# A change to a kernel

A Trainium2 kernel in raw Bass. Each change is traced through the code before it is run; then its result is given, and at the end why.

## The inputs

From the reference program:

~~~python
kernel_name = 'mk_gnn_resnorm_d1_gnn_r8_40db97'
~~~

The reference program's inputs, by name, type and shape:

~~~text
x: float32 [6250, 128]
src: int32 [100000]
dst: int32 [100000]
edge_type_8: int32 [100000]
node_type_8: int32 [6250]
L0_gnn_w_comp_k: float32 [8, 4]
L0_gnn_w_basis_k: float32 [4, 16384]
L0_gnn_w_comp_q: float32 [8, 4]
L0_gnn_w_basis_q: float32 [4, 16384]
L0_gnn_w_comp_v: float32 [8, 4]
L0_gnn_w_basis_v: float32 [4, 16384]
L0_gnn_w_comp_a: float32 [8, 4]
L0_gnn_w_basis_a: float32 [4, 16384]
L0_gnn_relation_pri: float32 [8, 8]
L0_gnn_relation_att: float32 [8, 8, 16, 16]
L0_gnn_relation_msg: float32 [8, 8, 16, 16]
L0_gnn_loop_weight: float32 [128, 128]
L0_gnn_bias: float32 [128]
~~~

## The kernel

This version passes the check below. Parts that the changes do not touch are left out, as marked.

~~~python
import concourse.bass as bass
from concourse import mybir
from contextlib import ExitStack
def graph_transformer_layer(
    nc: bass.Bass,
    x: bass.AP,
    src: bass.AP,
    dst: bass.AP,
    edge_type: bass.AP,
    node_type: bass.AP,
    comp_k: bass.AP,
    basis_k: bass.AP,
# ... lines 13 to 24 left out
):
    f32, i32, bf16 = mybir.dt.float32, mybir.dt.int32, mybir.dt.bfloat16
    ALU, ACT, AX = mybir.AluOpType, mybir.ActivationFunctionType, mybir.AxisListType
    P = 128
    N, D = x.shape
    E = src.shape[0]
    T, H, DK, _ = rel_att.shape
    NB = comp_k.shape[1]
# ... lines 33 to 35 left out
    BLOCKS = -(-N // P)
    NP = BLOCKS * P
    CB = 7
    CHUNKS = BLOCKS // CB
    CN = CB * P
    HALF = CN // 2
    assert CHUNKS * CB == BLOCKS and CN % 2 == 0 and HALF <= 512
    G = 32
    NBATCH = G // 4
    IL = 16
    IH = G // IL
    TROWS = 112
    TPR = 7
    TILES = TROWS * TPR
# ... lines 50 to 52 left out
    assert -(-E // P) <= TILES and TILES + BLOCKS - 1 <= P * TPR
    GROUPS = -(-(TILES + BLOCKS - 1) // G)
    IPR = 7
    ITEMS = P * IPR
    assert GROUPS * G <= ITEMS and GROUPS % 2 == 0
    W = D + H
    RW = 32
# ... lines 60 to 62 left out
    WORK = 4 * P + 2 * 4 * P + 2 * 4 * D + WR * 4 * W + 2 * IH * P + 3 * IH * P
    table = nc.dram_tensor("table", [NP * T, 2 * D], f32, kind="Internal").ap()
    tile_rows = nc.dram_tensor("tile_rows", [TILES, 3 * P], i32, kind="Internal").ap()
# ... lines 66 to 71 stand in the diff
        def sb(name, shape, dt=f32):
            return ctx.enter_context(nc.sbuf_tensor(name, shape, dt))
        def pb(name):
            return ctx.enter_context(nc.psum_tensor(name, [P, 512], f32))
        def sem(name):
            return ctx.enter_context(nc.semaphore(name))
        ident = sb("ident", [P, P])
        ones = sb("ones", [1, P])
        lane = sb("lane", [P, P])
        item_no = sb("item_no", [P, IPR])
        type_no = sb("type_no", [96, 1])
        Ba = sb("Ba", [P, NB, D])
        Wl = sb("Wl", [P, D])
        bias_ones = sb("bias_ones", [96, D // 2 + P // 2])
        bias3 = bias_ones[:, 0:D // 2].bitcast(bf16)
        ones3 = bias_ones[:, D // 2:D // 2 + P // 2].bitcast(bf16)
        q_all = sb("q_all", [P, BLOCKS * D])
        agg = sb("agg", [P, BLOCKS * W])
        ca = sb("ca", [P, BLOCKS * NB])
        neg_lane = sb("neg_lane", [P, ITEMS])
        rows_idx = sb("rows_idx", [P, ITEMS], i32)
        iblk = sb("iblk", [1, ITEMS], i32)
        carries = sb("carries", [1, ITEMS])
        carry = sb("carry", [1, 3 * ITEMS], bf16)
        car = carry[:, :].rearrange("p (k i) -> p k i", k=3)
        kv = sb("kv", [P, 2 * G * 2 * D])
        onehot = sb("onehot", [P, 2 * G * P])
        work = sb("work", [P, WORK])
        seg = sb("seg", [P, 2 * (IH * P + 1)])
        rows8 = sb("rows8", [1, 3 * H * G])
        end_run = sb("end_run", [1, 2 * H * G + 2])
        end_out = sb("end_out", [1, 2 * H * G])
# ... lines 104 to 109 stand in the diff
                self.tensor, self.size, self.at = tensor, size, at
            def take(self, n, rows=P):
                self.at += n
                assert self.at <= self.size
                return self.tensor[0:rows, self.at - n:self.at]
# ... lines 115 to 124 left out
        x_in = [s1.take(CN) for _ in range(2)]
        xT = s1.take(CN)
# ... lines 127 to 130 left out
        ntype = [w1.take(CN, 96).bitcast(i32) for _ in range(2)]
        is_type = [w1.take(CN // 2, 96).bitcast(bf16) for _ in range(2)]
# ... lines 133 to 143 left out
        coef_kv = h1.take(BLOCKS * 2 * NB)
# ... lines 145 to 152 left out
        coef_q = Space(onehot, 2 * G * P, at=2 * G * P - BLOCKS * NB).take(BLOCKS * NB)
        assert h1.at <= 2 * G * P - BLOCKS * NB
        a0 = Space(agg, BLOCKS * W)
# ... lines 156 to 166 left out
        hq = Space(onehot, 2 * G * P - BLOCKS * NB, at=G * P)
        Bq = hq.take(NB * D)
        x_q = [hq.take(CN) for _ in range(2)]
# ... lines 170 to 176 stand in the diff
        rden = s3.take(CB * H).rearrange("p (c h) -> p c h", c=CB)
        factor = [s3.take(NB * CB * H).rearrange("p (b c h) -> p b c h", b=NB, c=CB) for _ in range(2)]
        stats = s3.take(CB * 6).rearrange("p (c k) -> p c k", c=CB)
        mv = s3.take(CB * 2).rearrange("p (c k) -> p c k", c=CB)
        rstd = s3.take(CB)
        shift = s3.take(CB)
        eps = s3.take(1)
        h3 = Space(onehot, 2 * G * P)
        anb = [h3.take(NB * CN).rearrange("p (b n) -> p b n", b=NB) for _ in range(2)]
        PB = [pb(f"pb{i}") for i in range(8)]
        s_const = sem("s_const")
        s_bases_loaded = sem("s_bases_loaded")
        s_last_weights_loaded = sem("s_last_weights_loaded")
        s_comp_loaded = sem("s_comp_loaded")
        s_relations_loaded = sem("s_relations_loaded")
        s_setup = sem("s_setup")
# ... lines 193 to 233 left out
        s_gathered = [[sem(f"s_gathered{r}_{b}") for b in range(NBATCH)] for r in range(2)]
# ... lines 235 to 247 left out
        s_maxima = sem("s_maxima")
        s_weights = sem("s_weights")
        s_rise = sem("s_rise")
# ... lines 251 to 266 stand in the diff
        s_deviation = sem("s_deviation")
        s_inverse_deviation = sem("s_inverse_deviation")
        s_shift = sem("s_shift")
# ... lines 270 to 273 left out
        XU = ((0, 4), (4, CB))
        def slot_uses(slot):
            return len(range(slot, BLOCKS, SLOTS))
        def copied(n):
            return n * RG + (RG if n < BLOCKS - 1 else 2)
# ... lines 279 to 282 left out
        TILES_AT, STARTS_AT, BIAS_AT, QUERIES_AT = 4, 8, 24, BLOCKS - 4
        COLUMNS_AT = [12, 13, 15, 16, 18, 19, 20]
        ITEMS_AT = [34, 35, 37, 38]
# ... lines 286 to 292 stand in the diff
        LAST_SBANKS = [4, 5, 0, 2, 3]
        FIRST_PART = 3
        SPLIT = 4
        WEIGHS = [[], [], [0, 1], [2], [3], [4], [5, 6], [7]]
        wave_of = {b: (w[0], w[-1]) for w in WEIGHS for b in w}
        STAGE0 = 5
        QBANK = [4, 5, 6, 7, 0, 1, 3]
        QGROUPS = [(0, 2), (2, 4), (4, CB)]
# ... lines 301 to 306 stand in the diff
            if known(base) and base * per + k <= 0:
                return
            engine.wait_ge(s, base * per + k)
        def hold(engine):
            engine.wait_ge(s_const, 8)
# ... lines 312 to 314 left out
        def _(dve):
            n = [0]
            def did(ins, name=None):
                n[0] += 1
                ins.then_inc(s_setup, 1)
                if name:
                    mark[name] = n[0]
                dve.wait_ge(s_setup, n[0])
# ... lines 323 to 328 left out
            did(v.memset(pad_rows[:, 0:P], NP - 1))
# ... lines 330 to 344 left out
            def terms(n):
# ... lines 346 to 348 left out
                for b in range(NB):
                    if b % 2 == 0:
                        dve.wait_ge(s_projected, n * 2 + b // 2 + 1)
                    for kind in range(2):
# ... lines 353 to 357 left out
                        else:
                            dve.wait_ge(s_terms, n * TERMS + 2 * (b - 1) + kind + 1)
# ... lines 360 to 393 left out
            def bias_terms():
                dve.wait_ge(s_last_weights_loaded, 16 * 5)
# ... lines 396 to 402 left out
                    did(v.tensor_copy(bias3[32 * k:32 * k + 32, :], bias_p[32 * k:32 * k + 32, k, :]), "bias")
# ... lines 404 to 442 left out
            last = BLOCKS - 1
            for g in range(2, RG):
                dve.wait_ge(s_table_product, last * RG + g + 1)
                after(dve, s_table_stored[last % SLOTS], last // SLOTS, 16, 0)
                v.tensor_copy(stage_of(last, g), bank_of(g)).then_inc(s_table_split, 1)
            def combine(ch):
                for c0, c1 in QGROUPS:
                    for b in range(1, NB):
                        for c in range(c0, c1):
                            if b == 1:
                                dve.wait_ge(s_q_first, ch * CB + c + 1)
                            else:
                                dve.wait_ge(s_q_terms, (ch * CB + c0) * (NB - 1) + (b - 2) * (c1 - c0) + c - c0 + 1)
# ... lines 456 to 465 left out
            def products(g, par, use, b):
                dve.wait_ge(s_gathered[par][b], use * 64 + 64)
# ... lines 468 to 480 left out
            L = IH * P
# ... lines 482 to 487 left out
            def maxima(g, par, use):
# ... lines 489 to 498 left out
                def scans():
                    dve.wait_ge(s_segments[par], (use + 1) * 16 * IH)
# ... lines 501 to 574 left out
            def adding(g, halves, banks=SBANKS):
# ... lines 576 to 579 left out
                def add(i):
# ... lines 581 to 584 left out
                    v.tensor_tensor(a, a, PB[banks[i // 2 % len(banks)]][:, (i % 2) * 256:(i % 2) * 256 + W],
                                    ALU.add).then_inc(s_added, 1)
# ... lines 587 to 652 left out
            dve.wait_ge(s_added, GROUPS * G)
# ... lines 654 to 657 left out
            def products3(ch, par):
                ag = agg[:, bass.ds(ch * (CB * W), CB * W)].rearrange("p (c w) -> p c w", c=CB)
                chained(v.tensor_scalar(rden, ag[:, :, D:W], 1e-30, None, ALU.max), s_factors, ch * V3, 1)
                chained(v.reciprocal(rden, rden), s_factors, ch * V3, 2)
                cab = ca[:, bass.ds(ch * (CB * NB), CB * NB)].rearrange("p (c b) -> p b c", b=NB)
# ... lines 663 to 666 left out
                for c0, c1 in ((0, FIRST_PART), (FIRST_PART, CB)) if known(ch) and ch == 0 else ((0, CB),):
                    for b in range(NB):
                        pr = v.tensor_tensor(anb[par][:, b, c0 * D:c1 * D].rearrange("p (c h k) -> p c h k", c=c1 - c0, h=H),
                                             ag[:, c0:c1, 0:D].rearrange("p c (h k) -> p c h k", h=H),
                                             factor[par][:, b, c0:c1].unsqueeze(3).broadcast_to([P, c1 - c0, H, DK]),
                                             ALU.mult)
                    pr.then_inc(s_products_made, 1)
# ... lines 674 to 680 stand in the diff
                    dve.wait_ge(s_residual, ch * 2 + h + 1)
                    for c in range(c0, c1):
                        v.bn_stats(stats[:, c, :], y[par][:, c * D:(c + 1) * D]).then_inc(s_stats, 1)
# ... lines 684 to 699 left out
            def stage3(ch, par, first=False, final=False):
                if not final:
                    products3(ch + 1, 1 - par)
                if not first:
                    normalise(ch - 1, 1 - par)
                residual(ch, par)
            products3(0, 0)
            stage3(0, 0, first=True)
            stage3(1, 1)
            with dve.Fori(1, CHUNKS // 2) as it:
                stage3(it * 2, 0)
# ... lines 711 to 714 left out
        def _(sp):
# ... lines 716 to 724 left out
            def types_chunk(ch):
                if ch < 2:
                    sp.wait_ge(s_setup, mark[f"types_zero{ch}"])
# ... lines 728 to 734 left out
            sp.wait_ge(s_setup, mark["comp_zero"])
# ... lines 736 to 739 left out
            for kind, w in enumerate((basis_k, basis_v)):
                sp.dma_start(Bkv[:, :, kind, :], w.rearrange("b (i o) -> i b o", o=D)).then_inc(s_bases_loaded, 16)
            sp.wait_ge(s_setup, mark["rel_zero"])
# ... lines 743 to 749 left out
            def x_again(ch, par):
                after(sp, s_x_again_turned, ch - 1, CB, 0)
                hold(sp)
                rest = N - (CHUNKS - 1) * CN - (CB - 1) * P if known(ch) and ch == CHUNKS - 1 else P
                xi = x_q[par].rearrange("p (c d) -> p c d", c=CB)
                sp.dma_start(xi[:, 0:CB - 1, :],
                             x[bass.ds(ch * CN, (CB - 1) * P), :].rearrange("(c p) d -> p c d", p=P))\
                    .then_inc(s_x_again[par], 16)
                sp.dma_start(xi[0:rest, CB - 1, :], x[bass.ds(ch * CN + (CB - 1) * P, rest), :])\
                    .then_inc(s_x_again[par], 16)
            def indices(g, par):
                after(sp, s_scores, g - 2, NBATCH, NBATCH)
                hold(sp)
                sp.dma_start(idx_now[par][:, :], rows_idx[:, bass.ds(g * G, G)]).then_inc(s_indices[par], 16)
            def segments(g, par):
                after(sp, s_maxima, g - 2, MX, MX_TOP)
                hold(sp)
                seg3 = seg[:, par * (IH * P + 1):par * (IH * P + 1) + IH * P]\
                    .rearrange("p (i e) -> p i e", i=IH)
                for i in range(IH):
# ... lines 770 to 775 stand in the diff
                             basis_q.rearrange("b (i o) -> i b o", o=D)).then_inc(s_q_bases, 16)
                x_again(0, 0)
                x_again(1, 1)
                sp.wait_ge(s_items_copied, 2 * IPR)
                indices(0, 0)
                indices(1, 1)
            for n in range(BLOCKS):
                ch = n // CB + 2
                if n % CB == 2 and ch < CHUNKS:
# ... lines 785 to 788 left out
                if n == BLOCKS - 1:
# ... lines 790 to 793 left out
            segments(0, 0)
            segments(1, 1)
            assert CHUNKS % 2 == 1
            with sp.Fori(1, CHUNKS // 2) as it:
# ... lines 798 to 808 stand in the diff
            def load(ch, par):
                after(sp, s_residual, ch - 1, 2, 0)
                hold(sp)
                last = known(ch) and ch == CHUNKS - 1
                n = CB - 1 if last else CB
                xc = x3[par].rearrange("p (c d) -> p c d", c=CB)
                sp.dma_start(xc[:, 0:n, :],
                             x[bass.ds(ch * CN, n * P), :].rearrange("(c p) d -> p c d", p=P))\
# ... lines 817 to 822 stand in the diff
                last = known(ch) and ch == CHUNKS - 1
                n = CB - 1 if last else CB
                oc = yo.rearrange("p (c d) -> p c d", c=CB)
                sp.dma_start(out[bass.ds(ch * CN, n * P), :].rearrange("(c p) d -> p c d", p=P),
                             oc[:, 0:n, :]).then_inc(s_stored, 16)
                if last:
                    sp.dma_start(out[whole * P:N, :], oc[0:rest, n, :]).then_inc(s_stored, 16)
            assert CHUNKS % 2 == 1
            load(0, 0)
            load(1, 1)
            with sp.Fori(0, CHUNKS // 2 - 1) as it:
                load(it * 2 + 2, 0)
                store(it * 2)
                load(it * 2 + 3, 1)
                store(it * 2 + 1)
            load(CHUNKS - 1, 0)
            for ch in range(CHUNKS - 3, CHUNKS):
                store(ch)
            sp.wait_ge(s_stored, 16 * (CHUNKS + 1))
        @block.gpsimd
        def _(pool):
            g_ = nc.gpsimd
            g_.memset(ident[:, :], 0.0).then_inc(s_const, 1)
# ... lines 846 to 865 left out
            pool.wait_ge(s_setup, mark["pad"])
# ... lines 867 to 878 left out
            pool.dma_start(Ba[:, :, :], basis_a.rearrange("b (i o) -> i b o", o=D)).then_inc(s_last_weights_loaded, 16)
            pool.dma_start(Wl[:, :], loop_w).then_inc(s_last_weights_loaded, 16)
            for k in range(3):
                pool.dma_start(bias_in[32 * k:32 * k + 1, :], bias.rearrange("(a d) -> a d", a=1))\
                    .then_inc(s_last_weights_loaded, 16)
            pool.wait_ge(s_setup, mark["tiles"])
# ... lines 885 to 895 left out
            for k in range(IPR):
                pair = pairs[k % 2]
# ... lines 898 to 902 left out
            pool.wait_ge(s_setup, mark["item_tile"])
# ... lines 904 to 907 left out
            pool.wait_ge(s_setup, mark["item_block"])
# ... lines 909 to 932 left out
            last = ITEMS - 1
# ... lines 934 to 974 left out
        def _(act):
            a_ = nc.scalar
            act.wait_ge(s_setup, mark["comp_zero"])
# ... lines 978 to 980 left out
            act.wait_ge(s_setup, mark["rel_zero"])
# ... lines 982 to 989 left out
            def copy_x(ch, u):
                c0, c1 = XU[u]
                act.wait_ge(s_x_turned, ch * 2 + u + 1)
                after(act, s_projected, (ch - 1) * CB + c1, 2, 0)
                a_.activation(xT[:, c0 * P:c1 * P], PB[0][:, 0:(c1 - c0) * P], ACT.Copy).then_inc(s_xT_copied, 1)
# ... lines 995 to 1007 left out
            def copy_table(n, g):
                act.wait_ge(s_table_product, n * RG + g + 1)
                after(act, s_table_stored[n % SLOTS], n // SLOTS, 16, 0)
                a_.activation(stage_of(n, g), bank_of(g), ACT.Copy).then_inc(s_table_copied, 1)
# ... lines 1012 to 1028 left out
            def copy_again(ch, u):
                c0, c1 = 4 * u, min(4 * u + 4, CB)
                act.wait_ge(s_x_again_turned, ch * CB + c1)
# ... lines 1032 to 1034 left out
            def query_first(ch, final=False):
                for c in range(CB):
                    act.wait_ge(s_q_product, ch * CB + c + 1)
                    hold(act)
                    a_.activation(q_all[:, bass.ds((ch * CB + c) * D, D)], PB[QBANK[c]][:, 0:D], ACT.Copy,
                                  scale=coef_q[:, bass.ds((ch * CB + c) * NB, 1)]).then_inc(s_q_first, 1)
                    if not final and c in (3, CB - 1):
                        copy_again(ch + 1, c // 4)
            def first_hot(b):
                after(act, s_one_hot, b, 1, 0)
                hold(act)
                for u in range(4):
                    square = a_.activation(sq[:, u, :], lane[:, :], ACT.Square,
                                           bias=neg_lane[:, bass.ds(b * 4 + u, 1)])
# ... lines 1049 to 1051 left out
                a_.activation(onehot[:, bass.ds(b * (4 * P), 4 * P)], sq[:, :, :].rearrange("p u e -> p (u e)"),
                              ACT.Relu, bias=1.0, scale=-1.0).then_inc(s_one_hot, 1)
            assert CHUNKS <= NBATCH
            act.wait_ge(s_table_product, BLOCKS * RG)
            act.wait_ge(s_items_copied, 2 * IPR)
            act.wait_ge(s_stage0, STAGE0)
            act.wait_ge(s_coef_copied, CHUNKS)
# ... lines 1059 to 1068 left out
            def one_hot(g, par, b):
                after(act, s_one_hot, g, NBATCH, b)
                hold(act)
                for u in range(4):
                    square = a_.activation(sq[:, u, :], lane[:, :], ACT.Square,
                                           bias=neg_lane[:, bass.ds(g * G + b * 4 + u, 1)])
# ... lines 1075 to 1078 left out
                a_.activation(onehot[:, o:o + 4 * P], sq[:, :, :].rearrange("p u e -> p (u e)"), ACT.Relu,
                              bias=1.0, scale=-1.0).then_inc(s_one_hot, 1)
            def evacuate(g, b):
                act.wait_ge(s_one_hot_turned, g * NBATCH + b + 1)
                after(act, s_edge_queries, g, NBATCH, b - 1)
                a_.activation(spread[:, b % 2, :, :].rearrange("p u e -> p (u e)"), PB[0][:, :], ACT.Copy)\
                    .then_inc(s_spread_copied, 1)
            def carry_terms(g):
                after(act, s_maxima, g - 1, MX, MX_CARRY)
                hold(act)
                for k in range(3):
                    a_.activation(rows8[:, k * H * G:(k + 1) * H * G].rearrange("p (h i) -> p h i", h=H),
                                  car[:, k, bass.ds(g * G, G)].unsqueeze(1).broadcast_to([1, H, G]),
                                  ACT.Copy).then_inc(s_carry_terms, 1)
            def exponentials(g, b):
                if b == 0:
                    act.wait_ge(s_maxima, g * MX + MX_DIFF)
                if b == wave_of[b][0]:
                    after(act, s_weighted, g, NBATCH, b)
                    hold(act)
                after(act, s_item_sums, g, 2 * NBATCH, 2 * (b - WR) + 2)
                hold(act)
# ... lines 1101 to 1103 left out
                a_.activation(weights_of(b), d, ACT.Exp)
                a_.activation(wv[:, b % WR, :, D:W], d, ACT.Exp).then_inc(s_weights, 1)
            def rise_exp(g):
# ... lines 1107 to 1112 stand in the diff
                        carry_terms(g - 1)
                    if prev and s == 2:
                        exponentials(g - 1, 0)
                        exponentials(g - 1, 1)
                        rise_exp(g - 1)
                    elif prev:
# ... lines 1119 to 1122 left out
                    elif not final:
                        evacuate(g + 1, s + 2 - NBATCH)
                    if s + 3 < NBATCH:
                        if not (known(g) and g == 0):
# ... lines 1127 to 1132 stand in the diff
            group(0, 0, False)
            group(1, 1, True)
            with act.Fori(1, GROUPS // 2 - 1) as it:
                group(it * 2, 0, True)
                group(it * 2 + 1, 1, True)
# ... lines 1138 to 1155 stand in the diff
                k = (par * CB + c) % 2
                a_.activation(anT[:, k, :, :].rearrange("p b n -> p (b n)"), PB[k][:, :], ACT.Copy)\
                    .then_inc(s_products_copied, 1)
            def deviation(ch):
                act.wait_ge(s_mean_var, ch * CB + CB)
                a_.activation(rstd, mv[:, :, 1], ACT.Sqrt, bias=eps[:, 0:1]).then_inc(s_deviation, 1)
            def stage3(ch, par, first=False, final=False):
                for c in range(1, CB):
# ... lines 1164 to 1171 stand in the diff
            stage3(0, 0, first=True)
            stage3(1, 1)
            with act.Fori(1, CHUNKS // 2) as it:
                stage3(it * 2, 0)
                stage3(it * 2 + 1, 1)
            stage3(CHUNKS - 1, 0, final=True)
            deviation(CHUNKS - 1)
            act.wait_ge(s_shift, 1)
            act.wait_ge(s_stored, (CHUNKS - 1) * 16)
            for c in range(SPLIT, CB):
                a_.activation(yo[:, c * D:(c + 1) * D], y[0][:, c * D:(c + 1) * D], ACT.Identity,
                              bias=shift[:, c:c + 1], scale=rstd[:, c:c + 1]).then_inc(s_normalised, 1)
        @block.tensor
        def _(pe):
            t_ = nc.tensor
            def turn_x(ch, u):
# ... lines 1188 to 1190 left out
                c0, c1 = XU[u]
                for c in range(c0, c1):
                    mm = t_.transpose(PB[0][:, (c - c0) * P:(c - c0 + 1) * P], x_in[ch % 2][:, c * D:(c + 1) * D],
                                      ident[:, :])
                mm.then_inc(s_x_turned, 1)
                bank0.append((s_xT_copied, ch * 2 + u + 1))
            def coefficients(ch):
# ... lines 1198 to 1201 left out
                for c in range(CB):
                    mm = t_.matmul(bank[:, c * 4 * NB:(c + 1) * 4 * NB], is_type[ch % 2][:, c * P:(c + 1) * P],
                                   comp_s, start=True, stop=True)
                mm.then_inc(s_coef_product, 1)
                if ch > 0:
                    bank0.append((s_coef_copied, ch + 1))
            def turn_items(i):
# ... lines 1209 to 1212 left out
                for k in range(k0, k1):
                    t_.transpose(PB[0][:, (k - k0) * P:(k - k0 + 1) * P], (lanes, srcf)[a][:, k, :],
                                 ident[:, :]).then_inc(s_items_turned, 1)
# ... lines 1216 to 1228 left out
            def turn_kv(n):
                pe.wait_ge(s_terms, n * TERMS + TERMS)
                after(pe, s_kvT_copied, n, 1, 0)
                for kind in range(2):
                    mm = t_.transpose(PB[1][:, kind * P:(kind + 1) * P], kvn[:, n % 2, kind, :], ident[:, :])
                mm.then_inc(s_kv_turned, 1)
            def table_rows(n):
                pe.wait_ge(s_kvT_copied, n + 1)
                for kind, rel in enumerate((att, msg)):
                    for g in range(RG):
# ... lines 1239 to 1241 left out
                        mm = t_.matmul(PB[4 + g][:, kind * T * RW:(kind + 1) * T * RW], kvT[r, n % 2, kind, :],
                                       rel[r, :], start=True, stop=True)
                        if kind == 1:
                            mm.then_inc(s_table_product, 1)
            pe.wait_ge(s_const, 8)
            turn_x(0, 0)
            pe.wait_ge(s_setup, mark["comp"])
            coefficients(0)
            pe.wait_ge(s_bases_loaded, 16 * 2)
            for n in range(BLOCKS + 2):
# ... lines 1252 to 1267 left out
                if n == 2:
                    pe.wait_ge(s_setup, mark["att"])
# ... lines 1270 to 1272 left out
            def turn_again(ch, par, use, u):
                pe.wait_ge(s_x_again[par], (use + 1) * 32)
                after(pe, s_x_again_copied, ch, 2, u)
                for c in range(4 * u, min(4 * u + 4, CB)):
                    t_.transpose(PB[2][:, c % 4 * P:(c % 4 + 1) * P], x_q[par][:, c * D:(c + 1) * D],
                                 ident[:, :]).then_inc(s_x_again_turned, 1)
# ... lines 1279 to 1288 left out
            pe.wait_ge(s_coef_copied, CHUNKS)
            pe.wait_ge(s_table_copied, copied(BLOCKS - 1))
# ... lines 1291 to 1297 left out
            with pe.Fori(1, CHUNKS // 2) as it:
                query_products(it * 2, 0, it)
                query_products(it * 2 + 1, 1, it + 1)
            query_products(CHUNKS - 1, 0)
            pe.wait_ge(s_q_terms, BLOCKS * (NB - 1))
            pe.wait_ge(s_item_blocks, 32)
            L = IH * P
            HG = H * G
            def turn(g, par, b):
                pe.wait_ge(s_one_hot, g * NBATCH + b + 1)
                after(pe, s_spread_copied, g, NBATCH, b)
                for u in range(4):
                    o = (par * G + b * 4 + u) * P
                    mm = t_.transpose(PB[0][:, u * P:(u + 1) * P], onehot[:, o:o + P], ident[:, :])
                mm.then_inc(s_one_hot_turned, 1)
            def queries(g, b):
                blks = nc.values_load_multi_w_load_instructions(
                    iblk[0:1, bass.ds(g * G + b * 4, 4)], engines=(pe.engine,), min_val=0,
                    max_val=BLOCKS - 1, skip_runtime_bounds_check_because="clamped when written")[1]
                pe.wait_ge(s_spread_copied, g * NBATCH + b + 1)
                after(pe, s_products, g, NBATCH, b - 1)
                for u in range(4):
                    mm = t_.matmul(PB[2 + b % 2][:, u * D:(u + 1) * D], spread[:, b % 2, u, :],
                                   q_all[:, bass.ds(blks[u] * D, D)], start=True, stop=True)
                mm.then_inc(s_edge_queries, 1)
            def turn_scores(g, par):
                pe.wait_ge(s_scores, g * NBATCH + NBATCH)
                for i in range(IH):
                    mm = t_.transpose(PB[6][:, i * P:(i + 1) * P], score[:, par, i * P:(i + 1) * P], ident[:, :])
                mm.then_inc(s_scores_turned, 1)
            def turn_ends(g):
                pe.wait_ge(s_maxima, g * MX + MX_SCAN)
                after(pe, s_rise, g, 1, 0)
                for k, (scan, e) in enumerate(((fwd, P - 1), (bwd, 0))):
                    for i in range(IH):
                        dest = PB[7][0:1, k * HG:(k + 1) * HG].rearrange("p (h j) -> p h j", h=H)
                        mm = t_.transpose(dest[:, :, i * IL:(i + 1) * IL], scan[:, i * P + e:i * P + e + 1],
                                          ident[:, :])
                mm.then_inc(s_ends_turned, 1)
            def turn_carried(g):
                pe.wait_ge(s_maxima, g * MX + MX_CARRY)
                for k in range(2):
                    for i in range(IH):
                        o = (k * IH + i) * P
                        mm = t_.matmul(PB[7][:, k * IH + i:k * IH + i + 1], end_out[:, o:o + P],
                                       ones[0:1, 0:1], start=True, stop=True)
                mm.then_inc(s_carried_turned, 1)
            def turn_tops(g):
                pe.wait_ge(s_maxima, g * MX + MX_TOP)
                for i in range(IH):
                    mm = t_.transpose(PB[6][:, L + i * P:L + (i + 1) * P], bwd[:, i * P:(i + 1) * P],
                                      ident[:, :])
                mm.then_inc(s_tops_turned, 1)
            def place_rise(g, par):
                pe.wait_ge(s_maxima, g * MX + MX)
                t_.matmul(PB[7][:, 8:8 + H], onehot[0:1, par * G * P:par * G * P + P],
                          run_top[:, 2 * H:3 * H], start=True, stop=True).then_inc(s_rise_placed, 1)
            def sums(g, par, k, banks=SBANKS):
                b, h = k // 2, k % 2
                pe.wait_ge(s_weighted, g * NBATCH + b + 1)
                after(pe, s_added, g, G, min(2 * (k - len(banks)) + 2, 2 * (k - 2) + 2))
                for u in range(2):
                    o = (par * G + 2 * k + u) * P
# ... lines 1361 to 1369 stand in the diff
                        turn(g, par, s + 2)
                    elif not final:
                        turn(g + 1, p, s + 2 - NBATCH)
                    if prev and s == 0:
                        turn_scores(gp, p)
                    if prev and s == 1:
                        turn_carried(gp)
                    if s < 2:
                        halves = SUMS[s] if prev == 2 else []
                        whose = (g - 2, par)
                    else:
                        halves = SUMS[s] if prev else []
# ... lines 1382 to 1386 left out
                    elif not final:
                        queries(g + 1, 0)
                    if prev and s == 0:
                        turn_ends(gp)
                    if prev and s == 1:
                        turn_tops(gp)
                    for k in halves[1:]:
                        sums(*whose, k)
# ... lines 1395 to 1407 stand in the diff
                group(it * 2, 0, 2)
                group(it * 2 + 1, 1, 2)
            group(GROUPS - 2, 0, 2)
            group(GROUPS - 1, 1, 2, final=True)
            g = GROUPS - 1
# ... lines 1413 to 1419 left out
            sums(g - 1, 0, 15)
            place_rise(g, 1)
# ... lines 1422 to 1429 stand in the diff
                if known(ch) and ch == 0 and c == FIRST_PART:
                    pe.wait_ge(s_products_made, 2)
                after(pe, s_products_copied, ch, CB, c - 1)
                for b in range(NB):
# ... lines 1434 to 1471 stand in the diff
        "L0_gnn_relation_pri", "L0_gnn_relation_att", "L0_gnn_relation_msg",
        "L0_gnn_loop_weight", "L0_gnn_bias"]
def kernel(**inputs):
# ... lines 1475 to 1480 left out
    for name in _INS:
        a = _np.ascontiguousarray(inputs[name])
        arrays[f"in_{name}_dram"] = a
        args.append(nc.dram_tensor(f"in_{name}_dram", a.shape, _mybir.dt.from_np(a.dtype), kind="ExternalInput").ap())
    n, d = arrays["in_x_dram"].shape
    args.append(nc.dram_tensor("out_0_dram", (n, d), _mybir.dt.float32, kind="ExternalOutput").ap())
# ... lines 1487 to 1489 left out
~~~

## The check

Each version is built for the chip and then run in the instruction-level simulator with its race detector on. The run must end, and the outputs must be finite and agree with the reference within bounds. A version can fail by a data race, a semaphore race, a deadlock, NaN or inf, wrong values, a read of memory that it has not written, or a refusal by the build. The simulator fills memory that was never written with NaN and refuses most reads of bytes that still belong to an earlier tile. The race detector takes semaphore waits and drains, with what follows from them, as order. Queue order serves between TensorE's matmuls and transposes, except in the row-tile case below; on another engine it does not order a compute instruction's write after an earlier compute instruction's read, whatever the distance. It also counts as data races, when nothing orders them, two engines on one PSUM bank and 32-partition quadrant, reads included; two matmuls from different row tiles of one tiling mode into one bank and quadrant; and two Pool instructions in which different Q7 cores both read or both write the same 16 partitions, the cores being counted from each operand's start partition. A wait on an engine's compute instruction covers its earlier compute instructions. Most reads of SBUF or PSUM bytes last written under another tensor's name are refused, padding included.

## Change 1, to the kernel above

~~~diff
--- before.py
+++ after.py
@@ -66,6 +66,7 @@
     tile_blocks = nc.dram_tensor("tile_blocks", [2, TILES], f32, kind="Internal").ap()
     item_bias = nc.dram_tensor("item_bias", [ITEMS, P], f32, kind="Internal").ap()
     item_keys = nc.dram_tensor("item_keys", [3, ITEMS], f32, kind="Internal").ap()
+    base_rows = nc.dram_tensor("base_rows", [NP, D], f32, kind="Internal").ap()
     item_block = nc.dram_tensor("item_block", [1, ITEMS], i32, kind="Internal").ap()
     ctx = ExitStack()
     with ctx:
@@ -104,6 +105,7 @@
         run_top = sb("run_top", [1, 4 * H])
         cols = sb("cols", [P, 4])
         rise = sb("rise", [P, H])
+        pair = sb("pair", [P, 2 * D])
         idx_now = [sb(f"idx_now{r}", [P, G], i32) for r in range(2)]
         class Space:
             def __init__(self, tensor, size, at=0):
@@ -170,7 +172,7 @@
         xTq = hq.take(CN)
         s3 = Space(kv, 2 * G * 2 * D)
         x3 = [s3.take(CN) for _ in range(2)]
-        xT3 = [s3.take(CN) for _ in range(2)]
+        base3 = [s3.take(CN) for _ in range(2)]
         y = [s3.take(CN) for _ in range(2)]
         yo = s3.take(CN)
         anT = s3.take(2 * NB * P).rearrange("p (r b n) -> p r b n", r=2, b=NB)
@@ -251,16 +253,19 @@
         s_rescaled = sem("s_rescaled")
         s_weighted = sem("s_weighted")
         s_item_sums = sem("s_item_sums")
+        s_pair_loaded = sem("s_pair_loaded")
+        s_pair_turned = sem("s_pair_turned")
+        s_pairT_copied = sem("s_pairT_copied")
+        s_base_made = sem("s_base_made")
+        s_base_copied = sem("s_base_copied")
+        s_base_stored = sem("s_base_stored")
         s_added = sem("s_added")
         s_x3_loaded = [sem(f"s_x3_loaded{r}") for r in range(2)]
         s_factors = sem("s_factors")
         s_products_made = sem("s_products_made")
-        s_x3_turned = sem("s_x3_turned")
-        s_xT3_copied = sem("s_xT3_copied")
         s_products_turned = sem("s_products_turned")
         s_products_copied = sem("s_products_copied")
         s_block_multiplied = sem("s_block_multiplied")
-        s_layer_out = sem("s_layer_out")
         s_residual = sem("s_residual")
         s_stats = sem("s_stats")
         s_mean_var = sem("s_mean_var")
@@ -286,7 +291,10 @@
         ITEM_TURNS = [(0, 0, 4), (0, 4, IPR), (1, 0, 4), (1, 4, IPR)]
         MX_SCAN, MX_CARRY, MX_TOP, MX_DIFF, MX = 2, 12, 17, 18, 20
         V3 = 3
-        XAT = 3
+        PAIRS = GROUPS - 1
+        assert BLOCKS == 2 * PAIRS - 1
+        BASE_AT = 2 * 4 * H
+        TURN_PAIR_AT, BASE_PAIR_AT = 3, 6
         SUMS = [[12, 13], [14, 15]] + [[2 * k, 2 * k + 1] for k in range(6)]
         ADDS = [[11, 12], [13, 14, 15], [0]] + [[2 * k - 1, 2 * k] for k in range(1, 6)]
         SBANKS = [4, 5]
@@ -301,6 +309,8 @@
         mark = {}
         def weights_of(b):
             return PB[1][:, b % 2 * 4 * H:(b % 2 + 1) * 4 * H].rearrange("p (u h) -> p u h", u=4)
+        def pair_of(j):
+            return 1 if known(j) and j == PAIRS - 1 else 2
         def known(g):
             return isinstance(g, int)
         def after(engine, s, base, per, k):
@@ -674,7 +684,7 @@
             def residual(ch, par):
                 after(dve, s_normalised, ch - 1, CB, 0)
                 for h, (c0, c1) in enumerate(((0, 4), (4, CB))):
-                    dve.wait_ge(s_layer_out, ch * 2 + h + 1)
+                    dve.wait_ge(s_block_multiplied, ch * CB + c1)
                     v.scalar_tensor_tensor(y[par][:, c0 * D:c1 * D], PB[4 + 2 * par + h][:, 0:(c1 - c0) * D],
                                            0.0, x3[par][:, c0 * D:c1 * D], ALU.max, ALU.add)\
                         .then_inc(s_residual, 1)
@@ -770,6 +780,21 @@
                     sp.dma_start(seg3[:, i, :], item_bias[bass.ds(g * G + i * IL, IL), :]
                                  .rearrange("(a l) e -> a l e", a=1).broadcast_to([H, IL, P]))\
                         .then_inc(s_segments[par], 16)
+            def load_pair(j):
+                after(sp, s_base_stored, j, 16, 0)
+                hold(sp)
+                if pair_of(j) == 2:
+                    sp.dma_start(pair[:, :].rearrange("p (c d) -> p c d", c=2),
+                                 x[bass.ds(j * (2 * P), 2 * P), :].rearrange("(c p) d -> p c d", p=P))\
+                        .then_inc(s_pair_loaded, 16)
+                else:
+                    sp.dma_start(pair[0:N - j * 2 * P, 0:D], x[j * 2 * P:N, :]).then_inc(s_pair_loaded, 16)
+            def store_pair(j):
+                after(sp, s_base_copied, j, 1, 1)
+                hold(sp)
+                n = pair_of(j)
+                sp.dma_start(base_rows[bass.ds(j * (2 * P), n * P), :].rearrange("(c p) d -> p c d", p=P),
+                             pair[:, 0:n * D].rearrange("p (c d) -> p c d", c=n)).then_inc(s_base_stored, 16)
             def queries_in():
                 sp.wait_ge(s_stage0, STAGE0)
                 sp.dma_start(Bq.rearrange("p (b d) -> p b d", b=NB),
@@ -798,11 +823,23 @@
                 x_again(it * 2, 0)
                 x_again(it * 2 + 1, 1)
             x_again(CHUNKS - 1, 0)
-            with sp.Fori(1, GROUPS // 2) as it:
+            load_pair(0)
+            with sp.Fori(1, GROUPS // 2 - 1) as it:
                 indices(it * 2, 0)
                 segments(it * 2, 0)
+                store_pair(it * 2 - 2)
+                load_pair(it * 2 - 1)
                 indices(it * 2 + 1, 1)
                 segments(it * 2 + 1, 1)
+                store_pair(it * 2 - 1)
+                load_pair(it * 2)
+            for g in (GROUPS - 2, GROUPS - 1):
+                indices(g, g % 2)
+                segments(g, g % 2)
+                store_pair(g - 2)
+                load_pair(g - 1)
+            store_pair(PAIRS - 1)
+            sp.wait_ge(s_base_stored, 16 * PAIRS)
             sp.wait_ge(s_weighted, (GROUPS - 1) * NBATCH)
             whole = BLOCKS - 1
             rest = N - whole * P
@@ -817,6 +854,9 @@
                     .then_inc(s_x3_loaded[par], 16)
                 if last:
                     sp.dma_start(xc[0:rest, n, :], x[whole * P:N, :]).then_inc(s_x3_loaded[par], 16)
+                sp.dma_start(base3[par].rearrange("p (c d) -> p c d", c=CB),
+                             base_rows[bass.ds(ch * CN, CN), :].rearrange("(c p) d -> p c d", p=P))\
+                    .then_inc(s_x3_loaded[par], 16)
             def store(ch):
                 sp.wait_ge(s_normalised, ch * CB + CB)
                 hold(sp)
@@ -1107,6 +1147,14 @@
                 act.wait_ge(s_rise_placed, g + 1)
                 after(act, s_rescaled, g, 2, 0)
                 a_.activation(rise[:, :], PB[7][:, 8:8 + H], ACT.Exp).then_inc(s_rise, 1)
+            def copy_pair(j):
+                act.wait_ge(s_pair_turned, j + 1)
+                w = pair_of(j) * P
+                a_.activation(pair[:, 0:w], PB[1][:, BASE_AT:BASE_AT + w], ACT.Copy).then_inc(s_pairT_copied, 1)
+            def copy_base(j):
+                act.wait_ge(s_base_made, j + 1)
+                w = pair_of(j) * D
+                a_.activation(pair[:, 0:w], PB[1][:, BASE_AT:BASE_AT + w], ACT.Copy).then_inc(s_base_copied, 1)
             def group(g, par, prev, final=False):
                 for s in range(NBATCH):
                     if prev and s == 0:
@@ -1127,6 +1175,10 @@
                             one_hot(g, par, s + 3)
                     elif not final:
                         one_hot(g + 1, 1 - par, s + 3 - NBATCH)
+                    if prev and s == TURN_PAIR_AT:
+                        copy_pair(g - 1)
+                    if prev and s == BASE_PAIR_AT:
+                        copy_base(g - 1)
             act.wait_ge(s_q_terms, BLOCKS * (NB - 1))
             for b in range(2):
                 evacuate(0, b)
@@ -1138,18 +1190,11 @@
             group(GROUPS - 2, 0, True)
             group(GROUPS - 1, 1, True, final=True)
             carry_terms(GROUPS - 1)
-            def copy_x3(ch, par):
-                for u, (c0, c1) in enumerate(((0, 4), (4, CB))):
-                    act.wait_ge(s_x3_turned, ch * CB + c1)
-                    after(act, s_layer_out, ch - 1, 2, 0)
-                    a_.activation(xT3[par][:, c0 * P:c1 * P], PB[2 + u][:, 0:(c1 - c0) * P], ACT.Copy)\
-                        .then_inc(s_xT3_copied, 1)
             exponentials(GROUPS - 1, 0)
             exponentials(GROUPS - 1, 1)
             rise_exp(GROUPS - 1)
             for b in range(2, NBATCH):
                 exponentials(GROUPS - 1, b)
-            copy_x3(0, 0)
             def copy_products(ch, par, c):
                 act.wait_ge(s_products_turned, ch * CB + c + 1)
                 after(act, s_block_multiplied, ch, CB, c - 1)
@@ -1164,8 +1209,6 @@
                     copy_products(ch, par, c)
                     if c == 3 and not first:
                         deviation(ch - 1)
-                    if c == XAT + 1 and not final:
-                        copy_x3(ch + 1, 1 - par)
                 if not final:
                     copy_products(ch + 1, 1 - par, 0)
             copy_products(0, 0, 0)
@@ -1361,9 +1404,26 @@
                     mm = t_.matmul(PB[banks[k % len(banks)]][:, u * 256:u * 256 + W], onehot[:, o:o + P],
                                    wv[:, b % WR, h * 2 + u, :], start=True, stop=True)
                 mm.then_inc(s_item_sums, 1)
+            def turn_pair(j):
+                pe.wait_ge(s_pair_loaded, j * 16 + 16)
+                for c in range(pair_of(j)):
+                    mm = t_.transpose(PB[1][:, BASE_AT + c * P:BASE_AT + (c + 1) * P], pair[:, c * D:(c + 1) * D],
+                                      ident[:, :])
+                mm.then_inc(s_pair_turned, 1)
+            def base_pair(j):
+                pe.wait_ge(s_pairT_copied, j + 1)
+                for c in range(pair_of(j)):
+                    o = PB[1][:, BASE_AT + c * D:BASE_AT + (c + 1) * D]
+                    t_.matmul(o, pair[:, c * P:(c + 1) * P], Wl[:, :], start=True, stop=False)
+                    mm = t_.matmul(o, ones3, bias3, start=False, stop=True)
+                mm.then_inc(s_base_made, 1)
             def group(g, par, prev, final=False):
                 gp, p = g - 1, 1 - par
                 for s in range(NBATCH):
+                    if prev and s == TURN_PAIR_AT:
+                        turn_pair(g - 1)
+                    if prev and s == BASE_PAIR_AT:
+                        base_pair(g - 1)
                     if prev and s == 2:
                         place_rise(gp, p)
                     if s + 2 < NBATCH:
@@ -1395,13 +1455,8 @@
             turn(0, 0, 0)
             turn(0, 0, 1)
             queries(0, 0)
-            def turn_x3(ch, par, use):
-                last = known(ch) and ch == CHUNKS - 1
-                pe.wait_ge(s_x3_loaded[par], (use + (2 if last else 1)) * 16)
-                after(pe, s_xT3_copied, ch, 2, 0)
-                for c in range(CB):
-                    t_.transpose(PB[2 + c // 4][:, c % 4 * P:(c % 4 + 1) * P],
-                                 x3[par][:, c * D:(c + 1) * D], ident[:, :]).then_inc(s_x3_turned, 1)
+            pe.wait_ge(s_last_weights_loaded, 16 * 5)
+            pe.wait_ge(s_setup, mark["bias"])
             group(0, 0, 0)
             group(1, 1, 1)
             with pe.Fori(1, GROUPS // 2 - 1) as it:
@@ -1422,8 +1477,6 @@
             pe.wait_ge(s_products, GROUPS * NBATCH)
             for k in range(2 * NBATCH):
                 sums(g, 1, k, LAST_SBANKS)
-            pe.wait_ge(s_added, GROUPS * G)
-            turn_x3(0, 0, 0)
             def turn_products(ch, par, c):
                 if c == 0:
                     pe.wait_ge(s_products_made, 1 if known(ch) and ch == 0 else ch + 2)
@@ -1434,38 +1487,30 @@
                     mm = t_.transpose(PB[(par * CB + c) % 2][:, b * P:(b + 1) * P],
                                       anb[par][:, b, c * D:(c + 1) * D], ident[:, :])
                 mm.then_inc(s_products_turned, 1)
-            def stage3(ch, par, use_next=None):
+            def stage3(ch, par, use, final=False):
                 for c in range(CB):
                     if c + 1 < CB:
                         turn_products(ch, par, c + 1)
-                    elif use_next is not None:
+                    elif not final:
                         turn_products(ch + 1, 1 - par, 0)
                     if c % 4 == 0:
-                        pe.wait_ge(s_xT3_copied, ch * 2 + c // 4 + 1)
                         after(pe, s_residual, ch - 1, 2, 0)
+                    if c == 0:
+                        pe.wait_ge(s_x3_loaded[par], (use + 1) * 32 + (16 if known(ch) and ch == CHUNKS - 1 else 0))
+                    o = PB[4 + 2 * par + c // 4][:, c % 4 * D:(c % 4 + 1) * D]
+                    t_.matmul(o, ident[:, :], base3[par][:, c * D:(c + 1) * D], start=True, stop=False)
                     pe.wait_ge(s_products_copied, ch * CB + c + 1)
-                    o = PB[4 + 2 * par + c // 4][:, c % 4 * D:(c % 4 + 1) * D]
                     for b in range(NB):
                         mm = t_.matmul(o, anT[:, (par * CB + c) % 2, b, :], Ba[:, b, :],
-                                       start=(b == 0), stop=False)
+                                       start=False, stop=(b == NB - 1))
                     mm.then_inc(s_block_multiplied, 1)
-                    t_.matmul(o, xT3[par][:, c * P:(c + 1) * P], Wl[:, :], start=False, stop=False)
-                    mm = t_.matmul(o, ones3, bias3, start=False, stop=True)
-                    if c in (3, CB - 1):
-                        mm.then_inc(s_layer_out, 1)
-                    if c == XAT and use_next is not None:
-                        turn_x3(ch + 1, 1 - par, use_next)
             turn_products(0, 0, 0)
-            pe.wait_ge(s_last_weights_loaded, 16 * 5)
-            pe.wait_ge(s_setup, mark["bias"])
             stage3(0, 0, 0)
-            stage3(1, 1, 1)
-            with pe.Fori(1, CHUNKS // 2 - 1) as it:
+            stage3(1, 1, 0)
+            with pe.Fori(1, CHUNKS // 2) as it:
                 stage3(it * 2, 0, it)
-                stage3(it * 2 + 1, 1, it + 1)
-            stage3(CHUNKS - 3, 0, CHUNKS // 2 - 1)
-            stage3(CHUNKS - 2, 1, CHUNKS // 2)
-            stage3(CHUNKS - 1, 0)
+                stage3(it * 2 + 1, 1, it)
+            stage3(CHUNKS - 1, 0, CHUNKS // 2, final=True)
 _INS = ["x", "src", "dst", "edge_type_8", "node_type_8",
         "L0_gnn_w_comp_k", "L0_gnn_w_basis_k", "L0_gnn_w_comp_q", "L0_gnn_w_basis_q",
         "L0_gnn_w_comp_v", "L0_gnn_w_basis_v", "L0_gnn_w_comp_a", "L0_gnn_w_basis_a",
~~~

### Trace

1. Hunks in order.
   - New DRAM `base_rows` [NP, D].
   - New SBUF `pair` [P, 2D].
   - `xT3` becomes `base3` in the `kv` space, same size.
   - Six `s_pair_*`/`s_base_*` semaphores come in; `s_x3_turned`, `s_xT3_copied` and `s_layer_out` go.
   - Constants `PAIRS`, `BASE_AT = 2 * 4 * H`, `TURN_PAIR_AT, BASE_PAIR_AT = 3, 6`, and `pair_of`.
   - DVE `residual` waits on `s_block_multiplied`.
   - SP gets `load_pair`/`store_pair` in its group loop, and `load` also fetches `base3`.
   - ACT gets `copy_pair`/`copy_base` on PB[1] and loses `copy_x3`.
   - PE gets `turn_pair`/`base_pair` on PB[1] inside `group`, loses `turn_x3`, and `stage3` starts each block with `ident` times `base3`.

2. SP trips. `Fori(1, GROUPS // 2 - 1)` begins with it = 1: store 0, load 1, store 1, load 2. Its last trip, it = GROUPS/2-2, ends with store GROUPS-5, load GROUPS-4. The Python tail does store GROUPS-4, load GROUPS-3, then store GROUPS-3, load GROUPS-2 = PAIRS-1, and a final store of PAIRS-1. Every pair occurs once. PE and ACT run j = g-1 for g = 1..GROUPS-1, the same set. The last j is a known integer on all three engines, so `pair_of` gives 1 everywhere.

3. Does `pair` race? The chain is load (`s_pair_loaded` 16(j+1)), PE transpose (`s_pair_turned` j+1), ACT overwrite (`s_pairT_copied`), PE matmul (`s_base_made`), ACT overwrite (`s_base_copied`), SP store after `after(sp, s_base_copied, j, 1, 1)`, and the next load after `s_base_stored` 16(j+1). Each link waits for the one before, and each DMA semaphore has one transfer in flight. The last load is partial, and its remaining rows hold finite data of the same name. `BLOCKS == 2 * PAIRS - 1` makes the last store end at row NP. Closed.

4. Stage 3 counts. Each `load` adds 32, and the last adds 48. PE waits for (use+1)*32, plus 16 on the last. For CHUNKS-1, use is CHUNKS//2, matching CHUNKS//2 earlier loads on parity 0. `base_rows` is read after `s_base_stored` reaches 16*PAIRS. `load` waits for `s_residual` of chunk ch-2, which follows `s_block_multiplied`, so the old `base3` reads are over. `residual` waiting for ch*CB+c1 covers the last matmul of its half, because `s_block_multiplied` now follows the stop matmul. The wait on `s_added` that left PE is reached through `s_products_made`, since DVE waits for `s_added` before `products3`. Closed.

5. PSUM accumulation. In `base_pair`, each column group starts and finishes before the next starts, so clearing the bank's written bits loses no open sum. The same holds for the groups in PB[4 + ...]. ACT data in PB[1] outside the output is not changed by a start flag. The operands are fp32 with fp32 and bf16 with bf16, both legal.

6. Who else uses PB[1] during the group loop? `weights_of(b)` is `PB[1][:, b % 2 * 4 * H:...]`, columns 0 to 8H. ACT writes it in `exponentials` by `a_.activation(weights_of(b), d, ACT.Exp)`. The columns are disjoint from BASE_AT = 8H, but bank and quadrants are the same. The Trainium skill's PSUM page says two engines collide on one bank and quadrant even at disjoint columns. So each `turn_pair` and `base_pair` must be ordered against every `exponentials`.

7. Take g = 2, so j = 1. PE runs `turn_pair(1)` at the top of s = 3. ACT at s = 2 prints `exponentials(1, 0)`, `exponentials(1, 1)` and `rise_exp(1)`. The body of `elif prev:` is left out, but `WEIGHS` gives [0,1] at 2, [2] at 3, [3] at 4, [4] at 5, [5,6] at 6 and [7] at 7. Batch 2 therefore belongs to s = 3, and `copy_pair` is printed after that part of the step.

8. Does ACT wait for `turn_pair(1)` before `exponentials(1, 2)`? The printed waits in it are `s_weighted` >= 1*8+2 and `s_item_sums`, with index 16 + 2*(2 - WR) + 2 at most. The item sums lie no later than the few first halves of group 1, which PE issues at s = 2, before `turn_pair`, if they are in group 1 at all. The first wait on `s_pair_turned` comes in `copy_pair`, later on ACT. Nothing orders PE before ACT here.

9. Does PE wait for `exponentials(1, 2)`, then? Before s = 3 its sums are `SUMS[2]` = [0, 1], both b = 0, needing `s_weighted` >= 9. `queries(2, 3)` needs `s_spread_copied` >= 20 and `s_products` >= 18. `turn(2, 4)` needs `s_one_hot` >= 21, and `one_hot(2, ., 4)` is issued by ACT at s = 1. All lie before exponential 2 on ACT. `turn_pair` itself waits only for `s_pair_loaded` >= 32. SP issues that load after `segments(2, 0)`, which needs group 0's maxima, and after `store_pair(0)`: group 1's exponentials play no part. So the PE transpose and ACT's `exponentials(1, 2)` are unordered both ways on PB[1].

10. `base_pair(1)` at s = 6 repeats it. Its wait is `s_pairT_copied` >= 2, reached on ACT at s = 3. The sums before it are `SUMS[5]` = [6, 7], b = 3, so `s_weighted` >= 12. Exponential 4 on ACT at s = 5 needs `s_weighted` >= 12 too, and is neither waited for by PE nor held behind `s_base_made`. That is a second unordered pair. If DVE reads `weights_of(1)` for its product (those lines are left out), `s_weighted` >= 9 at PE's s = 3 does not cover batch 1 either.

11. Could a deadlock come earlier? PE at s = 3 waits for a load whose SP predecessors need group g-2 work and the previous `copy_base`, all earlier in every program. ACT's `copy_pair` needs PE's s = 3 only. No cycle appears. `pair` inside the Pool function is a local name, and 8H + 256 columns must fit 512, which small H allows.

12. Weighing: the data handoffs, counts and arithmetic hold. PB[1] is shared by PE writes and ACT exponentials with no wait in either direction, from the first group with `prev` onward. The forecast is a PSUM bank data race. The remaining doubt is the left-out lines around the exponentials.

Verdict before the run: it fails with a data race (chance of passing: 8 in 100).

### Result

The version failed with a data race.

~~~text
PsumBankConflict: PSUM bank conflict (core 0): PE WRITE(pb1) and the earlier DVE READ(pb1) both use PSUM bank 1, partitions 0-31, and nothing orders them: the earlier instruction is DVE instruction #659 and engine PE is only synchronized with DVE instructions through #656.
Prior Instruction I-1479 : DVE TensorTensor wait:S[s_weights]>=2 out=[dt.float32@work_set+3104:[[6016, 128], [136, 4], [1, 128]]] in=[dt.float32@kv_set+1152:[[16384, 128], [256, 4], [1, 128]], dt.float32@pb1_set+32:[[512, 128], [1, 32], [0, 16]]] op=AluOpType.mult  update:S[s_weighted]++1
Current Instruction I-9673 :  PE Matmult wait:S[s_pair_loaded]>=16 out=[dt.float32@pb1_set+64:[[512, 128], [1, 128]]] in=[dt.float32@ident_set:[[128, 128], [1, 128]], dt.float32@pair_set:[[256, 128], [1, 128]]] start_tensor_calc=True stop_tensor_calc=True is_transpose=True tile_size=(128, 128) tile_position=(0, 0) 
~~~

## Trying a fix

Steps 6 and 9: pb1_set+32 is `weights_of(1)`, read by the DVE multiply of group 0 batch 1; the PE write at pb1_set+64, `s_pair_loaded`>=16, is `turn_pair(0)`. Separate SBUF weights clear PB[1] for ACT writes and DVE reads alike, at both pair steps.

~~~diff
--- before.py
+++ after.py
@@ -107,4 +107,5 @@
         rise = sb("rise", [P, H])
         pair = sb("pair", [P, 2 * D])
+        exp_pair = sb("exp_pair", [P, 2 * 4 * H])
         idx_now = [sb(f"idx_now{r}", [P, G], i32) for r in range(2)]
         class Space:
@@ -309,5 +310,5 @@
         mark = {}
         def weights_of(b):
-            return PB[1][:, b % 2 * 4 * H:(b % 2 + 1) * 4 * H].rearrange("p (u h) -> p u h", u=4)
+            return exp_pair[:, b % 2 * 4 * H:(b % 2 + 1) * 4 * H].rearrange("p (u h) -> p u h", u=4)
         def pair_of(j):
             return 1 if known(j) and j == PAIRS - 1 else 2
~~~

PB[1] then serves only the pair chain in the group loop, and that chain is closed by its own waits. The weights keep their halves and the waits that already ordered both engines within one bank. The tensor adds 64 fp32 columns, 256 bytes a partition, to roughly 205 KiB of about 208. Space and a second fault in the new stage 3 are the remaining risks; both look small. Chance of passing: 85 in 100.

The patched version passed the check.

The run confirms that the patched version passes; it was not run on a chip. The patch cures the fault: PE keeps its place and no wait is added, so the pair work may still overlap the weights. It gives up 256 bytes a partition of SBUF. The one helper `weights_of` covers both pair steps and the last group too. `BASE_AT` still skips 64 columns of PB[1] that nothing in the group loop now uses.

## Why change 1 failed

The rule is on the Trainium skill's PSUM page: two engines on one bank and quadrant need an order, even at disjoint columns.

Before the change PE did not touch PB[1] inside the group loop. Only ACT and DVE shared it there, ordered by `s_weights` and by the wait on `s_weighted` at the start of each wave.

A run on a chip could meet this fault. The PSUM page reports TensorE writes against VectorE reads in one bank and quadrant raising `PSUM_COLLISION` (status 1004), with the reads mostly returning wrong data. This kernel on a chip: not run.

The trace in hindsight. Steps 6 to 10 decided it, with PE's waits at `turn_pair` reaching only batch 0.

The message names the DVE reader, which step 10 raised only conditionally because those lines were left out. It also comes from group 1, pair 0, where step 7 took group 2, pair 1. For that later trip the recount gives the same gap: `s_weighted` >= 9 is batch 0, and batch 1 needs 10.

The ACT conflicts of steps 9 and 10 follow from the printed waits if the left-out body of `elif prev:` places the exponentials as `WEIGHS` suggests, but they are not in the message. The patched version lacks them as well, since `exponentials` no longer writes PB[1]. The doubt in step 12 about left-out lines is settled for the DVE read. Step 11's space condition holds: 64 + 256 = 320 columns, within 512.

To carry over. When new matmuls are placed in spare columns of a PSUM bank already in use, list every access of another engine to the same bank and quadrants, and check that each one is ordered either before or after the new write. A wait for the batch that the last matmul consumed does not cover the batches after it.
